# A change to a kernel

A Trainium2 kernel in raw Bass. Each change is traced through the code before it is run; then its result is given, and at the end why.

## The inputs

From the reference program:

~~~python
kernel_name = 'mk_seq_postln_d1_jaxref_r8_668b85'
~~~

The reference program's inputs, by name, type and shape:

~~~text
L0_attn_x: float32 [1, 2048, 128]
L0_attn_q_proj_weight: float32 [128, 128]
L0_attn_k_proj_weight: float32 [128, 128]
L0_attn_v_proj_weight: float32 [128, 128]
L0_attn_o_proj_weight: float32 [128, 128]
L0_ffn_ln1_w: float32 [128]
L0_ffn_ln1_b: float32 [128]
L0_ffn_w_qkv: float32 [128, 384]
L0_ffn_w_proj: float32 [128, 128]
L0_ffn_ln2_w: float32 [128]
L0_ffn_ln2_b: float32 [128]
L0_ffn_gate_w: float32 [128, 8]
L0_ffn_gate_b: float32 [8]
L0_ffn_w1: float32 [8, 128, 512]
L0_ffn_w2: float32 [8, 512, 128]
~~~

## The kernel

This version passes the check below. Parts that the changes do not touch are left out, as marked.

~~~python
from contextlib import ExitStack
import numpy as np
import concourse.bass as bass
from concourse import mybir
ALU = mybir.AluOpType
ACT = mybir.ActivationFunctionType
AX = mybir.AxisListType
F32 = mybir.dt.float32
BF16 = mybir.dt.bfloat16
F32R = mybir.dt.float32r
U32 = mybir.dt.uint32
I32 = mybir.dt.int32
S = 2048
D = 128
H = 16
DK = D // H
E = 8
# ... lines 18 to 20 left out
P = 128
NP = 2
ROWS = NP * NP * DK
BLK = 512
NB = S // BLK
TB = BLK // P
G = 4
HG = H // G
PAIRS = H // 2
SCALE = float(1.0 / np.sqrt(DK))
VW = DK + 1
NSUB = 32
# ... lines 33 to 38 stand in the diff
OVER = 72.0
BELOW = 66.0
TS = 32
NT = 24
ROUNDS = NT * TS // P
SORTED = NT * TS
UP_AT = (25, 31, 38, 44, 50, 57)
TURN_AT = (29, 36, 42, 48, 54, 61)
DOWN_AT = (33, 40, 46, 53, 59, 63)
SORTED_AT = (22, 23)
TANH_AT = {at + 1: r for r, at in enumerate(UP_AT)}
SLOTS = 3
# ... lines 51 to 61 left out
def run_list():
    found, t = [], 0
    for a in (1, 2):
        for qb in range(NB):
# ... lines 66 to 70 left out
            for g, k0, k1 in spans:
                found.append(dict(a=a, qb=qb, g=g, k0=k0, k1=k1, t0=t, at=at, n=len(found), closes=k1 == T, opens=k0 == 0,
                                  last=g == G - 1, turn=((a - 1) * NB + qb) * G + g))
# ... lines 74 to 80 left out
def side_order(up, turn, down):
    ops = [(at, name, r) for name, places in (("up", up), ("turn", turn), ("down", down)) for r, at in enumerate(places)]
    return [(SORTED_AT[n], "sorted", n) for n in range(2)] + sorted(ops)
IN_SHADE = side_order(UP_AT, TURN_AT, DOWN_AT)
AT_END = side_order(*(range(first, first + 6 * ROUNDS, 6) for first in (30, 38, 43)))
OPS = len(IN_SHADE)
def taken(b, name, r):
    if b < NB - 1:
        return b * OPS + 1 + [(n, q) for _, n, q in IN_SHADE].index((name, r))
    order = [(n, q) for _, n, q in AT_END]
    return b * OPS + sum(n != "up" for n, _ in order[:order.index((name, r)) + 1])
def issued(b, name, r):
    return b * OPS + 1 + [(n, q) for _, n, q in (IN_SHADE if b < NB - 1 else AT_END)].index((name, r))
# ... lines 94 to 96 left out
def build(nc, xT_d, x_d, wa_d, wo_d, wqkv_d, wproj_d, ln1w_d, ln1b_d, ln2w_d, ln2b_d, gw_d, gb_d,
          w1_d, w2_d, cos_d, sin_d, ident_d, blk_d, cmask_d, iota_d, kc_d, out_d):
    ctx = ExitStack()
    with ctx:
        def sb(name, shape, dt=F32):
            return ctx.enter_context(nc.sbuf_tensor(name, shape, dt))
        def sem(name):
            return ctx.enter_context(nc.semaphore(name))
        KA = sb("key_rows", [P, G * S], F32R)
        QA = sb("query_rows", [P, 2 * G * BLK], F32R)
        QS = sb("query_rows_apart", [P, P], F32R)
# ... lines 108 to 116 left out
        xn = sb("x_rows", [P, S // P, D])
        early = sb("early_late", [P, 3 * S])
        xT, cos, sin = (early[:, n * S:(n + 1) * S] for n in range(3))
        cmask = early[:, S:S + BLK + 3 * P]
        zsl = early[:, 0:SORTED].rearrange("p (r d) -> p r d", d=D)
        yS = zsl
        W2 = early[:, S:3 * S]
        wa = sb("w_attn1", [P, 5 * D])
        wo = sb("w_out1", [P, D])
        wqkv = sb("w_attn2", [P, 3 * D])
        wproj = sb("w_out2", [P, D])
        qa = sb("q_work", [P, BLK])
        qr = sb("q_rotated", [P, BLK])
        ka = sb("k_work", [P, BLK])
        kr = sb("k_rotated", [P, BLK])
# ... lines 132 to 137 stand in the diff
        tg = sqk[:, 0:4 * BLK].bitcast(F32).rearrange("p (n t) -> p n t", n=2)
        zb = sb("z_rows", [P, TB, D])
        att = sb("attn_rows", [P, TB, D])
        hT = sb("h_cols", [P, BLK])
        yb = wa[:, 0:TB * D].rearrange("p (i d) -> p i d", i=TB)
        xg = [early[:, 2 * BLK:3 * BLK], qa[:, :]]
        hTs2 = ka
        w1s = [stage[:, g, :] for g in range(4)]
        w2s = [stage[:, 4 + g, :] for g in range(3)] + [early[:, 3 * BLK:4 * BLK]]
        def w2_of(b, r):
            if b < NB - 1 or r % 2 == 0:
                return w2s
# ... lines 150 to 161 left out
        ident = sb("ident", [P, P])
        blkf = sb("blk_f", [P, H])
        blk = sb("blk", [P, H], BF16)
        before = sb("before", [P, P])
# ... lines 166 to 181 left out
        st = sb("ln_stats", [P, TB, 6])
# ... lines 183 to 199 left out
        ints = sb("slot_numbers", [P, 64], I32)
        dest, owner = ints[:, 0:TB], ints[0:1, 16:16 + NT]
        z_sorted = nc.dram_tensor("z_sorted", (SORTED, D), F32, kind="Internal").ap()
        y_sorted = nc.dram_tensor("y_sorted", (SORTED, D), F32, kind="Internal").ap()
        k_scratch = nc.dram_tensor("k_scratch", (2, NP, NP, DK, H, S), F32, kind="Internal").ap()
        q_scratch = nc.dram_tensor("q_scratch", (2, NP, NP, DK, H, S), F32, kind="Internal").ap()
        ps = ctx.enter_context(nc.psum_tensor("ps", [P, 8, BLK], F32))
        sums, ps7 = ps[:, 6, :], ps[:, 7, :]
        ps7r = ps7.rearrange("p (i d) -> p i d", i=TB)
        ld_a, ld_w, ld_x, ld_e, ld_c = (sem(n) for n in ("ld_a", "ld_w", "ld_x", "ld_e", "ld_cmask"))
        ld_b = [sem(f"ld_b{b}") for b in range(NB)]
        ld_m, ld_k, z_clear = sem("ld_m"), sem("ld_k"), sem("z_clear")
        init, zeros_set = sem("init"), sem("zeros_set")
        dch, pch = sem("dve_chain"), sem("pool_chain")
        S_set, exp, pv, evac_done, recip, pt, normed, cut_done = (
            sem(n) for n in ("scores", "exp", "values_mm", "sums_taken", "recip", "turned", "normed", "cut"))
        att_set, post_t, post_e, post_p, post_x = (sem(n) for n in ("att_set", "post_t", "post_e", "post_p", "post_x"))
        diag_set, bound_mm, bound_taken, ok_set, ok_mm, flag = (
            sem(n) for n in ("bound_diag_set", "bound_mm", "bound_taken", "ok_set", "ok_mm", "flag"))
        A = {}
        for a in (1, 2):
            s = {}
            for n in ("q_proj", "k_proj", "v_proj", "q_taken", "k_taken", "v_taken", "q_split", "k_split",
                      "sq_q", "sq_k", "nk_mm", "nk_max", "nq_mm", "nq_taken"):
                s[n] = sem(f"a{a}_{n}")
            for n in ("staged", "scored", "masked", "max", "exp", "turned", "copied", "summed", "unit", "att"):
                s["gen_" + n] = sem(f"a{a}_gen_{n}")
            A[a] = s
        k_out = [sem(f"k_out{b}") for b in range(NB)]
        q_out = [sem(f"q_out{b}") for b in range(NB)]
        k_rows = [sem(f"k_rows{b}") for b in range(NB)]
        k_early = [sem(f"k_rows_early{g}") for g in range(G)]
        k_late, mask_free, gen_passed = sem("k_rows_late"), sem("cmask_free"), sem("general_passed")
        q_rows = [sem(f"q_rows{n}") for n in range(2)]
        for n in ("k_sum", "q_sum", "q_cut"):
            A[1][n] = sem(f"a1_{n}")
        z, zT, hTs, kbd, low_mm, low_taken = (
            sem(n) for n in ("a2_z", "a2_zT", "a2_hT", "k_blockdiag_set", "low_mm", "low_taken"))
        m_z, m_zT, m_h, m_g, m_oh, m_rank, m_dest, m_owner = (
            sem(f"m_{n}") for n in ("z", "zT", "h", "g", "oh", "rank", "dest", "owner"))
        m_w1, m_w2, m_x = sem("m_w1_staged"), sem("m_w2_staged"), sem("m_x_taken")
        m_sent, m_sorted, m_side, m_taken, m_arg, m_tanh, m_hid, m_stored, m_back, m_out, m_done = (
            sem(f"m_{n}") for n in ("rows_sent", "rows_sorted", "side_mm", "side_taken", "tanh_arg", "tanh", "hid",
                                    "y_stored", "y_back", "out", "done"))
        def side_bank(b, k):
            return 7 if b < NB - 1 else 7 - k % 4
        def score_banks(t, p):
            at = 2 * ((2 * t + p) % SLOTS)
            return ps[:, at:at + 2, :]
        KAv = KA[:, :].rearrange("p (g t) -> p g t", g=G)
        QAv = QA[:, :].rearrange("p (s g t) -> p s g t", s=2, g=G)
        kaf, qaf = KAv.bitcast(F32), QAv.bitcast(F32)
        values_of = {1: V, 2: V2}
        Vv, V2v = (t[:, :].rearrange("p (k h w) -> p k h w", h=H, w=VW) for t in (V, V2))
# ... lines 254 to 263 left out
        def _(sp):
            sp.dma_start(wa[:, :], wa_d).then_inc(ld_a, 16)
            for b in range(NB):
# ... lines 267 to 270 left out
                if b == 0:
                    for t, s in ((blkf, blk_d), (ident, ident_d)):
# ... lines 273 to 283 left out
            def rows_in(rows, scratch, a, g0, g1, t0, t1, done):
                src = scratch[a - 1].rearrange("i j d (g f) t -> f (i j d) g t", f=HG)
                for f in range(HG):
                    sp.dma_start(rows[f * ROWS:(f + 1) * ROWS], src[f, :, g0:g1, t0:t1]).then_inc(done, 16)
# ... lines 288 to 312 left out
            sp.dma_start(xn[:, :, :], x_d.rearrange("(t p) d -> p t d", p=P)).then_inc(ld_x, 16)
            sp.dma_start(cmask, cmask_d).then_inc(ld_c, 16)
            sp.wait_ge(zeros_set, 1)
            for n in range(ROUNDS // 2):
                sp.dma_start(z_sorted[2 * n * P:2 * (n + 1) * P, :].rearrange("(r p) d -> p r d", p=P),
                             half[:, 0, 0:2 * D].rearrange("p (r d) -> p r d", d=D)).then_inc(z_clear, 16)
            def scored(a, b):
                sp.wait_ge(S_set, 2 * first_step(a, b + 1))
                sp.wait_ge(gen_passed, (a - 1) * NB + b + 1)
# ... lines 322 to 331 left out
            sp.wait_ge(gen_passed, NB)
# ... lines 333 to 350 left out
            def rows_out(b):
                sp.wait_ge(m_out, b + 1)
                sp.dma_start(out_d[b * BLK:(b + 1) * BLK, :].rearrange("(i p) d -> p i d", p=P),
                             xn[:, b * TB:(b + 1) * TB, :]).then_inc(m_done, 16)
# ... lines 355 to 364 left out
        def _(pe):
            def mm(out, l, r, start=True, stop=True):
                return nc.tensor.matmul(out, l, r, start=start, stop=stop, skip_group_check=True)
            def turned(out, rows, m=P):
                for i in range(TB):
                    last = nc.tensor.transpose(out[0:m, i * P:(i + 1) * P], rows(i), ident[:, :])
                return last
            def project1(b):
                s = A[1]
                pe.wait_ge(ld_b[b], 48)
                src = xT[:, b * BLK:(b + 1) * BLK]
                for n in (2, 3, 0, 1):
                    name = "q" if n < 2 else "k"
                    pe.wait_ge(s[name + "_taken"], b)
                    mm(ps[:, n, :], wa[:, n * D:(n + 1) * D], src).then_inc(s[name + "_proj"], 1)
                pe.wait_ge(s["v_taken"], b)
                for i in range(TB):
                    last = mm(ps[:, 4, i * D:(i + 1) * D], src[:, i * P:(i + 1) * P], wa[:, 4 * D:5 * D])
                last.then_inc(s["v_proj"], 1)
# ... lines 384 to 387 left out
            def project2_keys(b):
# ... lines 389 to 391 left out
                mm(ps7, wqkv[:, D:2 * D], hT[:, :]).then_inc(s["k_proj"], 1)
            def project2_queries(b):
# ... lines 394 to 396 left out
                mm(ps7, wqkv[:, 0:D], hT[:, :]).then_inc(s["q_proj"], 1)
            def project2_values(b):
# ... lines 399 to 401 left out
                for i in range(TB):
                    last = mm(ps[:, 7, i * D:(i + 1) * D], hT[:, i * P:(i + 1) * P], wqkv[:, 2 * D:3 * D])
                last.then_inc(s["v_proj"], 1)
            def key_norms(a, b):
# ... lines 406 to 414 left out
                mm(ps[0:H, 7, :], blk[:, :], sq[:, 1, :]).then_inc(s["nk_mm"], 1)
            def query_norms(a, b):
                s = A[a]
                if a == 1:
# ... lines 419 to 421 left out
                    for i in range(TB):
                        mm(ps[:, 5, i * H:(i + 1) * H], sq[:, 2, i * P:(i + 1) * P], blk[:, :])
# ... lines 424 to 427 left out
                mm(ps[0:H, 6 if a == 1 else 7, :], blk[:, :], sq[:, 0, :]).then_inc(s["nq_mm"], 1)
            def lows(b, i):
# ... lines 430 to 434 left out
                mm(ps7, sq[:, 2, i * P:(i + 1) * P], kblk[:, :]).then_inc(low_mm, 1)
            def bounds(a, *after):
# ... lines 437 to 439 left out
                mm(ps[:, 7, 0:H], onesf[0:H, :], kdg[:, :]).then_inc(bound_mm, 1)
            def count_ok(a, *after):
# ... lines 442 to 444 left out
                mm(ps[0:1, 7, 0:1], oks[:, 1:2], onesf[:, 0:1]).then_inc(ok_mm, 1)
# ... lines 446 to 454 left out
            def general(a, qb, steps):
# ... lines 456 to 462 left out
                with pe.If(bad[a] != 0):
                    pe.wait_ge(exp, 2 * steps + 2)
                    with pe.Fori(0, G) as g:
                        with pe.Fori(0, TB) as i:
                            with pe.Fori(0, HG) as hh:
                                pe.wait_ge(s["gen_staged"], g * (TB * HG) + i * HG + hh + (qb * units + 1))
                                for c in range(banks):
                                    last = mm(ps[:, c, :], QS[:, :], KA[:, bass.ds(g * S + c * BLK, BLK)])
                                last.then_inc(s["gen_scored"], 1)
                                for c in range(banks):
# ... lines 473 to 476 left out
                                    for j in range(TB):
                                        last = mm(ps[:, 4, 0:VW], gen_pT[:, j * P:(j + 1) * P],
                                                  vals[:, bass.ds(g * (HG * VW) + hh * VW + (c * TB + j) * H * VW, VW)],
                                                  c == j == 0, c == banks - 1 and j == TB - 1)
                                last.then_inc(s["gen_summed"], 1)
                    pe.wait_ge(s["gen_unit"], (qb + 1) * units)
            def scores(step):
                r, t = step["r"], step["t"]
                for p in range(2):
                    if 2 * t + p:
                        pe.wait_ge(exp, 2 * t + p)
                    for hh in range(2):
                        rows = slice((2 * p + hh) * ROWS, (2 * p + hh + 1) * ROWS)
                        last = mm(score_banks(t, p)[:, hh, step["lo"]:BLK],
                                  KAv[rows, r["g"], step["kt"] * P:(step["kt"] + 1) * P],
                                  QAv[rows, r["qb"] % 2, r["g"], step["lo"]:BLK])
                    last.then_inc(S_set, 1)
            def values(step, p):
# ... lines 495 to 501 left out
                for odd in range(2):
# ... lines 503 to 505 left out
                    for hh in range(2):
# ... lines 507 to 509 left out
                        src = Pr[:, t % KEPT, h, :].rearrange("k (j o q) -> k j o q", o=2, q=P)[:, first:, odd, :]
                        last = mm(sums[at:at + VW, 2 * p * P + first * P:2 * (p + 1) * P], w, src,
                                  start=step["start"] and p == 0, stop=step["stop"])
                last.then_inc(pv, 1)
            def turn(r, after):
# ... lines 515 to 519 left out
                turns[0] = r["turn"] + 1
# ... lines 521 to 523 left out
            def post_project(n):
                pe.wait_ge(post_e, n + 1)
                for i in range(TB):
                    last = mm(ps[:, 7, i * D:(i + 1) * D], attT[:, i * P:(i + 1) * P], (wo if n < NB else wproj)[:, :])
                last.then_inc(post_p, 1)
            def z_turn(b):
                turn_taken()
                pe.wait_ge(z, b + 1)
                turned(ps7, lambda i: zb[:, i, :]).then_inc(zT, 1)
            def m_turn(b):
                pe.wait_ge(m_z, b + 1)
                turned(ps7, lambda i: zb[:, i, :]).then_inc(m_zT, 1)
            def m_gate(b):
                pe.wait_ge(m_h, b + 1)
                for i in range(TB):
                    last = mm(ps[:, 7, i * E:(i + 1) * E], hT[:, i * P:(i + 1) * P], gw[:, :])
                last.then_inc(m_g, 1)
            def m_ranks(b):
                pe.wait_ge(m_oh, b + 1)
                mm(ps[:, 7, 0:(TB + 1) * E], onesf[:, :], small[:, 0:(TB + 1) * E], True, False)
                mm(ps[:, 7, 0:TB * E], before[:, :], oh[:, :, :].rearrange("p i e -> p (i e)"), False, True).then_inc(m_rank, 1)
            def side_free(b, k, needs=None):
# ... lines 546 to 549 left out
                for name, r in ([AT_END[k - 4][1:]] if k >= 4 else []) + ([needs] if needs else []):
                    if name == "up":
                        pe.wait_ge(m_x, r + 1)
                    else:
                        pe.wait_ge(m_taken, taken(b, name, r))
            def m_sorted_turn(b, k, n):
                pe.wait_ge(m_sorted, 16 * (b + 1))
                side_free(b, k)
                for r in range(4 * n, min(ROUNDS, 4 * n + 4)):
                    last = nc.tensor.transpose(ps[:, side_bank(b, k), r % 4 * P:(r % 4 + 1) * P], zsl[:, r, :], ident[:, :])
                last.then_inc(m_side, 1)
            def m_up(b, k, r, halves=(0, 1)):
                if 0 in halves:
                    pe.wait_ge(m_w1, 4 * (b * ROUNDS + r + 1))
                    side_free(b, k, ("sorted", 1))
                for n in halves:
                    c = slice(n * HID // 2, (n + 1) * HID // 2)
                    for g in range(4):
                        last = mm(ps[g * TS:(g + 1) * TS, side_bank(b, k), c], slots(4 * r + g), w1_of(b, r)[g][:, c])
                if 1 in halves:
                    last.then_inc(m_side, 1)
            def m_hid_turn(b, k, r):
                pe.wait_ge(m_hid, b * ROUNDS + r + 1)
                side_free(b, k)
                for c in range(TB):
                    last = nc.tensor.transpose(ps[:, side_bank(b, k), c * P:(c + 1) * P], xg[r % 2][:, c * P:(c + 1) * P], ident[:, :])
                last.then_inc(m_side, 1)
            def m_down(b, k, r, halves=(0, 1)):
                if 0 in halves:
                    pe.wait_ge(m_w2, 4 * (b * ROUNDS + r + 1))
                    side_free(b, k, ("turn", r))
                for c in (c for n in halves for c in (2 * n, 2 * n + 1)):
                    for g in range(4):
                        last = mm(ps[g * TS:(g + 1) * TS, side_bank(b, k), 0:D], hTs2[:, c * P + g * TS:c * P + (g + 1) * TS],
                                  w2_of(b, r)[g][:, c * P:(c + 1) * P], c == 0, c == TB - 1)
                if 1 in halves:
                    last.then_inc(m_side, 1)
            side_op = dict(sorted=m_sorted_turn, up=m_up, turn=m_hid_turn, down=m_down)
            def run(r, side, freed, old):
                mine = [run_step(r, n) for n in range(r["k1"] - r["k0"])]
                keys_there(r)
                for n, step in enumerate(mine):
# ... lines 592 to 597 left out
                    if n == TURN_STEP and old and old[-1]["r"]["closes"]:
                        turn(old[-1]["r"], next((c[1:] for c in reversed(freed) if c[0] < pos), None))
                    if n == TURN_STEP and r["last"]:
# ... lines 601 to 623 left out
            def side_of(a, qb):
# ... lines 625 to 628 left out
                if a == 2 and qb:
                    b = qb - 1
                    todo.update({10: [lambda: m_turn(b)], 11: [lambda: m_gate(b)], 13: [lambda: m_ranks(b)]})
                    for k, (at, name, r) in enumerate(IN_SHADE):
                        if name in ("up", "down"):
# ... lines 634 to 663 left out
                    pe.wait_ge(q_rows[qb % 2], RDMA * (2 * (a - 1) + qb // 2 + 1))
                    side, freed = side_of(a, qb), freed_in(a, qb)
                    for r in runs_in(a, qb):
                        mine = run(r, side, freed, mine)
            for p in range(2):
                values(mine[-2], p)
            values(mine[-1], 0)
            values(mine[-1], 1)
            turn(RUNS[-1], None)
            b = NB - 1
            post_turn(2 * NB - 1)
            post_project(2 * NB - 1)
# ... lines 676 to 681 stand in the diff
        def _(act):
            def exps(step):
                r, t, lo = step["r"], step["t"], step["lo"]
                for p in range(2):
                    act.wait_ge(pv, 2 * (t + LEAD - KEPT) + p + 1)
                    act.wait_ge(S_set, 2 * t + p + 1)
                    nc.scalar.activation(Pr[:, t % KEPT, 2 * p:2 * p + 2, lo:BLK], score_banks(t, p)[:, :, lo:BLK],
                                         ACT.Exp, bias=-SHIFT[r["a"]], scale=SCALE).then_inc(exp, 1)
            bad = {}
            def general(a, qb):
                s = A[a]
                banks, older = general_tiles(a, qb)
# ... lines 694 to 709 left out
            def attention(a, qb):
                for r in runs_in(a, qb):
                    for n in range(r["k1"] - r["k0"]):
                        exps(run_step(r, n))
                        if n == TURN_STEP and r["last"]:
                            general(a, qb)
                        if a == 2 and qb and r["at"] + n in TANH_AT:
                            tanh(qb - 1, TANH_AT[r["at"] + n])
            def tanh(b, r):
                act.wait_ge(m_arg, b * ROUNDS + r + 1)
                nc.scalar.activation(tg[:, r % 2, :], tg[:, r % 2, :], ACT.Tanh,
                                     scale=float(np.sqrt(2.0 / np.pi) * 0.044715)).then_inc(m_tanh, 1)
            def first_parts(b, name, work, p3, n):
# ... lines 723 to 726 left out
                nc.scalar.activation(rounded(p3, b), work[:, :], ACT.Copy)
                nc.scalar.activation(sq[:, n, :], work[:, :], ACT.Square).then_inc(s["sq_k" if n else "q_cut"], 1)
            act.wait_ge(init, 2)
            for b in range(NB):
                first_parts(b, "k", ka, k3, 1)
                first_parts(b, "q", qa, q3, 0)
                act.wait_ge(A[1]["v_proj"], b + 1)
                nc.scalar.activation(Vv[:, b * TB:(b + 1) * TB, :, 0:DK],
                                     ps[:, 4, :].rearrange("p (i h d) -> p i h d", i=TB, h=H),
                                     ACT.Copy).then_inc(A[1]["v_taken"], 1)
            for a in (1, 2):
                for qb in range(NB):
                    attention(a, qb)
            b = NB - 1
            def stage_up(r):
                for g in range(4):
                    e = act.value_load(owner[0:1, 4 * r + g:4 * r + g + 1], min_val=0, max_val=E - 1)
                    nc.scalar.activation(w1_of(b, r)[g], W1[:, bass.ds(e * HID, HID)], ACT.Copy).then_inc(m_w1, 1)
# ... lines 745 to 760 stand in the diff
            def link(ins):
                chain[0] += 1
                ins.then_inc(pch, 1)
                pool.wait_ge(pch, chain[0])
            def split1(b):
                s = A[1]
                pool.wait_ge(s["k_taken"], b + 1)
                nc.gpsimd.tensor_tensor(ka[:, :], ka[:, :], kr[:, :], ALU.add).then_inc(s["k_sum"], 1)
                pool.wait_ge(s["q_taken"], b + 1)
                nc.gpsimd.tensor_tensor(qa[:, :], qa[:, :], qr[:, :], ALU.add).then_inc(s["q_sum"], 1)
                pool.wait_ge(s["sq_k"], b + 1)
                nc.gpsimd.tensor_tensor(k3[:, b, 1, :], ka[:, :], k3[:, b, 0, :], ALU.subtract).then_inc(s["k_split"], 1)
# ... lines 773 to 781 left out
            def row_out(b, i):
                nc.gpsimd.indirect_dma_start(out=z_sorted, out_offset=bass.IndirectOffsetOnAxis(ap=dest[:, i:i + 1], axis=0),
                                             in_=zb[:, i, :], in_offset=None).then_inc(m_sent, 16)
            def pace(step):
                pool.wait_ge(exp, 2 * step)
            def experts(b):
                pool.wait_ge(m_dest, b + 1)
                if b == 0:
                    pool.wait_ge(z_clear, 16 * ROUNDS // 2)
                row_out(b, 0)
                if b == NB - 1:
                    for i in range(1, TB):
                        row_out(b, i)
                pool.wait_ge(m_owner, b + 1)
                if b == 0:
                    pool.wait_ge(ld_m, 16 * (1 + E))
                    for n in range(NB):
                        pool.wait_ge(k_out[n], 64)
                for r in range(ROUNDS):
                    mine = [pool.value_load(owner[0:1, t:t + 1], min_val=0, max_val=E - 1) for t in range(4 * r, 4 * r + 4)]
                    if b < NB - 1:
                        if r == 0:
                            row_out(b, 1)
                        else:
# ... lines 806 to 829 stand in the diff
            pool.sem_inc(init, 1)
            pool.sem_inc(pv, 2 * LEAD)
            pool.sem_inc(exp, 2)
            for b in range(NB):
                split1(b)
            link(nc.gpsimd.memset(V2[:, :], 1.0))
            pool.sem_inc(init, 1)
            for b in range(NB):
                pool.wait_ge(A[1]["v_taken"], b + 1)
            for qb in range(NB):
                for r in runs_in(1, qb):
                    for i in range(TB):
                        cut(run_step(r, qb * TB + i))
# ... lines 843 to 845 left out
        def _(dve):
            chain = [0]
            def link(ins):
                chain[0] += 1
                ins.then_inc(dch, 1)
                dve.wait_ge(dch, chain[0])
            tt, ts, copy = nc.vector.tensor_tensor, nc.vector.tensor_scalar, nc.vector.tensor_copy
            def mark(ins, s, n):
                ins.then_inc(s, 1)
                dve.wait_ge(s, n)
            def rsqrt(y, v, h, t, turns):
                link(ts(y.bitcast(I32), v.bitcast(I32), -0.5, 1597463007.0, ALU.mult, ALU.add))
                link(ts(h, v, -0.5, None, ALU.mult))
                for _ in range(turns):
                    link(tt(t, y, y, ALU.mult))
                    link(tt(t, t, h, ALU.mult))
                    link(nc.vector.scalar_tensor_tensor(out=y, in0=t, scalar=1.5, in1=y, op0=ALU.add, op1=ALU.mult))
            def layernorm(dst, src):
# ... lines 864 to 869 stand in the diff
                v, y, h, t = (nw[:, n, :] for n in range(4))
                link(ts(v, mv[:, :, 1], EPS, None, ALU.add))
                rsqrt(y, v, h, t, 3)
                for i in range(TB):
                    ins = ts(dst[:, i, :], src[:, i, :], mv[:, i, 0:1], nw[:, 1, i:i + 1], ALU.subtract, ALU.mult)
                return ins
            def rotate1(b):
                s = A[1]
                c = slice(b * BLK, (b + 1) * BLK)
                dve.wait_ge(ld_b[b], 48)
                dve.wait_ge(s["k_proj"], 2 * b + 2)
                dve.wait_ge(s["k_split"], b)
                tt(ka[:, :], ps[:, 2, :], cos[:, c], ALU.mult)
                tt(kr[:, :], ps[:, 3, :], sin[:, c], ALU.mult).then_inc(s["k_taken"], 1)
                dve.wait_ge(s["q_proj"], 2 * b + 2)
                dve.wait_ge(s["q_split"], b)
                tt(qa[:, :], ps[:, 0, :], cos[:, c], ALU.mult)
                tt(qr[:, :], ps[:, 1, :], sin[:, c], ALU.mult).then_inc(s["q_taken"], 1)
            def norms1(b):
# ... lines 889 to 891 left out
                tt(sq[:, 2, :], q3[:, b, 0, :], k3[:, b, 0, :], ALU.mult).then_inc(s["sq_q"], 1)
                take_key_norms(1, b)
                take_query_norms(1, b)
            def take_key_norms(a, b):
# ... lines 896 to 899 left out
                if b:
                    link(tt(kmx[:, 0:1], kmx[:, 0:1], kmx[:, 1:2], ALU.max))
            def take_query_norms(a, b):
# ... lines 903 to 908 left out
                if b:
                    link(tt(qmx[:, 0:1], qmx[:, 0:1], qmx[:, 1:2], ALU.max))
            def bound(a):
                u, y, h, t = (bw[:, m:m + 1] for m in range(4))
                link(ts(u, qmx[:, 0:1], kmx[:, 0:1], 1e-20, ALU.mult, ALU.add))
                rsqrt(y, u, h, t, 2)
                link(tt(u, u, y, ALU.mult))
                ts(kdg[:, :], ident[0:H, 0:H], u, 1.03, ALU.mult, ALU.mult).then_inc(diag_set, 1)
                dve.wait_ge(bound_mm, a)
                mark(ts(small_u[:, :], ps[:, 7, 0:H], (SHIFT[a] + OVER) / SCALE, None, ALU.is_le), bound_taken, a)
            def check(a):
# ... lines 920 to 922 left out
                link(tt(oks[:, 0:1], oks[:, 0:1], oks[:, 2:3], ALU.mult))
                ts(oks[:, 1:2], oks[:, 0:1], -1.0, 1.0, ALU.mult, ALU.add).then_inc(ok_set, 1)
# ... lines 925 to 928 left out
            def general(a, qb):
# ... lines 930 to 935 left out
                with dve.If(bad[a] != 0):
                    if a == 1:
                        dve.wait_ge(ld_c, 16)
                    dve.wait_ge(z_clear, 16 * ROUNDS // 2)
                    dve.wait_ge(ld_k, 16)
                    dve.wait_ge(q_rows[qb % 2], RDMA * (2 * (a - 1) + qb // 2 + 1))
                    with dve.Fori(0, G) as g:
                        with dve.Fori(0, TB) as i:
                            with dve.Fori(0, HG) as hh:
                                unit = g * (TB * HG) + i * HG + hh
                                chained = unit * each + qb * units * each
                                ts(QS[:, :], QA[:, bass.ds(g * BLK + i * P + qb % 2 * G * BLK, P)].bitcast(F32),
                                   of_head[:, bass.ds(hh, 1)], None, ALU.mult).then_inc(s["gen_staged"], 1)
                                dve.wait_ge(s["gen_scored"], unit + (qb * units + 1))
                                if a == 1:
                                    tt(ps[:, banks - 1, :], ps[:, banks - 1, :], cmask[:, bass.ds(i * -P + 3 * P, BLK)], ALU.add
# ... lines 952 to 962 left out
                                ts(gen_att[:, bass.ds(i * D + g * (HG * DK) + hh * DK, DK)], ps[:, 4, 0:DK], gen_rec[:, 0:1], None,
                                   ALU.mult).then_inc(s["gen_unit"], 1)
                    dve.wait_ge(s["gen_unit"], (qb + 1) * units)
                dve.sem_inc(gen_passed, 1)
# ... lines 967 to 972 left out
            def evac(r):
# ... lines 974 to 976 left out
                elif r["closes"]:
                    ins = tt(accs[:, :], sums, half[:, r["g"], :], ALU.add)
                else:
                    ins = copy(half[:, r["g"], :], sums)
                ins.then_inc(evac_done, 1)
            def norm(n):
# ... lines 983 to 986 left out
                for p in range(2):
                    o = att[:, :, (g * HG + 2 * p) * DK:(g * HG + 2 * p + 2) * DK].rearrange("q i (h d) -> q i h d", h=2)
                    ins = tt(o, v[:, p, :, :, 0:DK], rec[:, p].unsqueeze(3).to_broadcast([P, TB, 2, DK]), ALU.mult)
                ins.then_inc(normed, 1)
            def post(n):
                qb = n % NB
                dve.wait_ge(post_t, n + 1)
                copy(attT[:, :], ps7).then_inc(post_e, 1)
                dve.wait_ge(post_p, n + 1)
                xb = xn[:, qb * TB:(qb + 1) * TB, :]
                if n == 0:
                    dve.wait_ge(ld_x, 16)
                mark(tt(xb if n < NB else yb[:, :, :], xb, ps7r, ALU.add), post_x, n + 1)
            def rows_to_h(b, due):
                xb = xn[:, b * TB:(b + 1) * TB, :]
                link(layernorm(xb, xb))
                due(11)
                y, v, h, t = (nw[:, n, :] for n in (1, 4, 5, 6))
                link(tt(v, y, y, ALU.mult))
                link(tt(v, v, mv[:, :, 1], ALU.mult))
                link(ts(v, v, EPS, None, ALU.add))
                rsqrt(y, v, h, t, 3)
                for i in range(TB):
                    ins = ts(zb[:, i, :], xb[:, i, :], y[:, i:i + 1], None, ALU.mult)
                ins.then_inc(z, 1)
            def split2(b, due):
# ... lines 1013 to 1016 left out
                ts(hT[:, :], ps7, ln[:, 0:1], ln[:, 1:2], ALU.mult, ALU.add).then_inc(hTs, 1)
# ... lines 1018 to 1028 left out
                tt(k3[:, b, 1, :], ka[:, :], k3[:, b, 0, :], ALU.subtract).then_inc(s["k_split"], 1)
                tt(sq[:, 1, :], ka[:, :], ka[:, :], ALU.mult).then_inc(s["sq_k"], 1)
# ... lines 1031 to 1039 left out
                tt(sq[:, 0, :], qa[:, :], qa[:, :], ALU.mult).then_inc(s["sq_q"], 1)
                tt(q3[:, b, 1, :], qa[:, :], q3[:, b, 0, :], ALU.subtract).then_inc(s["q_split"], 1)
                if b == 0:
                    tt(kblk[:, :].rearrange("p (h t) -> p h t", h=H),
# ... lines 1044 to 1054 left out
            def route(b):
                xb = xn[:, b * TB:(b + 1) * TB, :]
                layernorm(zb, yb).then_inc(m_z, 1)
                dve.wait_ge(m_zT, b + 1)
                ts(hT[:, :], ps7, ln[:, 2:3], ln[:, 3:4], ALU.mult, ALU.add).then_inc(m_h, 1)
                link(tt(xb, xb, yb[:, :, :], ALU.add))
                dve.wait_ge(m_g, b + 1)
                link(tt(lg[:, :, :], ps[:, 7, 0:TB * E].rearrange("p (i e) -> p i e", i=TB),
                        gb[:, :].unsqueeze(1).to_broadcast([P, TB, E]), ALU.add))
                for i in range(TB):
                    ins = nc.vector.max(mx8[:, i, :], lg[:, i, :])
                link(ins)
                for i in range(TB):
                    ins = nc.vector.max_index(ix8[:, i, :], mx8[:, i, :], lg[:, i, :])
                link(ins)
                link(copy(ixf[:, :], ix8[:, :, 0]))
                for i in range(TB):
                    ins = ts(oh[:, i, :], iota[:, :], ixf[:, i:i + 1], None, ALU.is_equal)
                link(ins)
                if b == 0:
                    dve.wait_ge(ld_k, 16)
                    link(nc.vector.memset(cum[:, 0, :], 0.0))
                for i in range(TB):
                    ins = tt(cum[:, i + 1, :], cum[:, i, :], oh[:, i, :], ALU.add)
                    if i < TB - 1:
                        link(ins)
                ins.then_inc(m_oh, 1)
                dve.wait_ge(m_rank, b + 1)
                count = ps[:, 7, TB * E:(TB + 1) * E]
                marks = wide[:, 0:E * BLK // TS].rearrange("p (e k) -> p e k", e=E)
                link(tt(marks, count.unsqueeze(2).to_broadcast([P, E, BLK // TS]),
                        fills.unsqueeze(1).to_broadcast([P, E, BLK // TS]), ALU.is_gt))
                link(nc.vector.tensor_reduce(ntile, marks, AX.X, ALU.add))
                sums_of = wide[:, 0:2 * E * E].rearrange("p (a e) -> p a e", e=E)
                link(tt(sums_of, ntile.unsqueeze(1).to_broadcast([P, 2 * E, E]), tri, ALU.mult))
                link(nc.vector.tensor_reduce(ends, sums_of, AX.X, ALU.add))
                link(tt(place, ps[:, 7, 0:TB * E].rearrange("p (i e) -> p i e", e=E),
                        ends[:, 0:E].unsqueeze(1).to_broadcast([P, TB, E]), ALU.add))
                link(tt(place, place, oh[:, :, :], ALU.mult))
                link(nc.vector.tensor_reduce(destf, place, AX.X, ALU.add))
                mark(copy(dest, destf), m_dest, b + 1)
                passed = wide[:, 0:NT * E].rearrange("p (t e) -> p t e", e=E)
                link(tt(passed, ends[:, E:2 * E].unsqueeze(1).to_broadcast([P, NT, E]),
                        numbers.unsqueeze(2).to_broadcast([P, NT, E]), ALU.is_le))
                link(nc.vector.tensor_reduce(tilef, passed, AX.X, ALU.add))
                mark(ts(owner, tilef[0:1, :], float(E - 1), None, ALU.min), m_owner, b + 1)
            def gelu_arg(b, r):
                x, t = xg[r % 2], tg[:, r % 2, :]
                if b < NB - 1:
                    link(tt(t, x, x, ALU.mult))
                nc.vector.scalar_tensor_tensor(out=t, in0=t, scalar=1.0 / 0.044715, in1=x, op0=ALU.add, op1=ALU.mult
                                               ).then_inc(m_arg, 1)
            def gelu(b, r):
                dve.wait_ge(m_tanh, b * ROUNDS + r + 1)
                x, t = xg[r % 2], tg[:, r % 2, :]
                nc.vector.scalar_tensor_tensor(out=x, in0=t, scalar=1.0, in1=x, op0=ALU.add, op1=ALU.mult
# ... lines 1111 to 1120 stand in the diff
                        continue
                    n = taken(b, name, r)
                    dve.wait_ge(m_side, issued(b, name, r))
                    side = ps[:, side_bank(b, k), :]
                    if name == "sorted":
                        c = sorted_cols(r)
                        mark(ts(c, side[:, 0:c.shape[1]], ln[:, 2:3], ln[:, 3:4], ALU.mult, ALU.add), m_taken, n)
                    elif name == "up":
                        mark(copy(xg[r % 2], side), m_taken, n)
                        gelu_arg(b, r)
                    elif name == "turn":
                        mark(copy(hTs2[:, :], side), m_taken, n)
                    else:
                        mark(ts(yS[:, r, :], side[:, 0:D], 0.5, None, ALU.mult), m_taken, n)
# ... lines 1135 to 1141 stand in the diff
            def attention(a, qb):
                events = []
                for r in runs_in(a, qb):
                    end = r["at"] + r["k1"] - r["k0"]
                    events.append((end + 1, lambda r=r: evac(r)))
                    if r["closes"] and not r["last"]:
                        events.append((end + TURN_STEP, lambda r=r: norm(r["turn"])))
                    if r["last"]:
                        events.append((r["at"] + TURN_STEP, lambda: general(a, qb)))
                events.sort(key=lambda e: e[0])
                def due(step):
                    while events and events[0][0] <= step:
# ... lines 1154 to 1164 left out
                elif a == 1 or qb == 0:
                    if n == NB:
                        dve.wait_ge(z_clear, 16 * ROUNDS // 2)
                        link(ts(before[:, :], cmask[:, 3 * P:4 * P], 0.0, None, ALU.is_lt))
                        dve.sem_inc(mask_free, 1)
                    due(10)
                    rows_to_h(n - 1, due)
                    split2(n - 1, due)
                    if n == NB:
                        due(BOUND2_AT)
                        bound(2)
                        check(2)
# ... lines 1177 to 1187 stand in the diff
                due(S)
            nc.vector.memset(half[:, 0, 0:2 * D], 0.0).then_inc(zeros_set, 1)
            nc.vector.memset(sums, 0.0)
            link(nc.vector.memset(onesf[:, :], 1.0))
            dve.wait_ge(ld_w, 32)
            copy(blk[:, :], blkf[:, :]).then_inc(init, 1)
            rotate1(0)
            norms1(0)
            rotate1(1)
            for b in range(1, NB):
                if b + 1 < NB:
                    rotate1(b + 1)
                norms1(b)
            dve.wait_ge(ld_e, 16 * 10)
            dve.wait_ge(init, 3)
            for a in (1, 2):
                for qb in range(NB):
                    attention(a, qb)
            norm(2 * NB * G - 1)
            settled(2, NB - 1)
# ... lines 1208 to 1219 stand in the diff
    def by_column(w, swapped=False):
        w = np.asarray(w).reshape(D, H, DK // 2, 2)
        return (w[:, :, :, ::-1] if swapped else w).reshape(D, H, DK).transpose(0, 2, 1).reshape(D, D)
    x = inputs["L0_attn_x"].reshape(S, D)
    wq = np.asarray(inputs["L0_attn_q_proj_weight"]).T
    wk = np.asarray(inputs["L0_attn_k_proj_weight"]).T
    wv = np.asarray(inputs["L0_attn_v_proj_weight"]).T
    wqkv = np.asarray(inputs["L0_ffn_w_qkv"])
    inv = (1.0 / THETA ** (np.arange(0, DK, 2, dtype=np.float32) / np.float32(DK))).astype(np.float32)
    ang = np.arange(S, dtype=np.float32)[None, :] * inv[:, None]
    c, s = np.cos(ang).astype(np.float32), np.sin(ang).astype(np.float32)
    cos = np.repeat(np.repeat(c, 2, axis=0), H, axis=0)
    sin = np.repeat(np.stack([-s, s], axis=1).reshape(DK, S), H, axis=0)
    p = np.arange(P)
    given = dict(
        xT=np.asarray(x).T, x=x,
        wa=np.concatenate([by_column(wq), by_column(wq, True), by_column(wk), by_column(wk, True), wv], axis=1),
        wo=np.asarray(inputs["L0_attn_o_proj_weight"]).T,
        wqkv=np.concatenate([by_column(wqkv[:, 0:D]), by_column(wqkv[:, D:2 * D]), wqkv[:, 2 * D:]], axis=1),
# ... lines 1239 to 1243 left out
        cos=cos, sin=sin, ident=np.eye(P, dtype=np.float32),
# ... lines 1245 to 1247 left out
        kc=np.concatenate([np.tile(np.concatenate([
            TS * np.tril(np.ones((E, E)), -1).ravel(), np.tril(np.ones((E, E))).ravel(),
            TS * np.arange(BLK // TS), np.arange(NT), np.zeros(2 * P - 2 * E * E - BLK // TS - NT - HG)]).astype(np.float32), (P, 1)),
            (p[:, None] // ROWS == np.arange(HG)[None, :]).astype(np.float32)], axis=1),
# ... lines 1252 to 1262 left out
~~~

## The check

Each version is built for the chip and then run in the instruction-level simulator with its race detector on. The run must end, and the outputs must be finite and agree with the reference within bounds. A version can fail by a data race, a semaphore race, a deadlock, NaN or inf, wrong values, a read of memory that it has not written, or a refusal by the build. The simulator fills memory that was never written with NaN and refuses most reads of bytes that still belong to an earlier tile.

## Change 1, to the kernel above

~~~diff
--- before.py
+++ after.py
@@ -33,6 +33,7 @@
 LOWS = H * NSUB // P
 LEAD = 4
 KEPT = 3
+WARM = 8
 OLD = (NB - 1) * TB
 RDMA = 16 * HG
 SHIFT = {1: 0.0, 2: 58.0}
@@ -132,6 +133,7 @@
         accs, attT = qr, kr
         half = sb("sums_so_far", [P, 2, BLK])
         gen_p, gen_pT, gen_att = half[:, 0, :], half[:, 1, :], kr
+        yback = half[:, 0, :].rearrange("p (i d) -> p i d", i=TB)
         sqk = sb("squares_blockdiag", [P, 3 * BLK + H * NSUB], BF16)
         sq = sqk[:, 0:3 * BLK].rearrange("p (n t) -> p n t", n=3)
         kblk = sqk[:, 3 * BLK:]
@@ -676,6 +678,8 @@
             m_turn(b)
             m_gate(b)
             m_ranks(b)
+            for n in range(WARM):
+                mm(ps[:, 0, :], ident[:, :], attT[:, :])
             for k, (_, name, r) in enumerate(AT_END):
                 side_op[name](b, k, r)
         @block.scalar
@@ -745,16 +749,14 @@
             act.wait_ge(m_owner, NB)
             for r in range(4):
                 stage_up(r)
-            for r in range(ROUNDS + 1):
-                if r < ROUNDS:
-                    k = [q[1:] for q in AT_END].index(("up", r))
-                    act.wait_ge(m_side, issued(b, "up", r))
-                    nc.scalar.activation(xg[r % 2], ps[:, side_bank(b, k), :], ACT.Copy)
-                    nc.scalar.activation(tg[:, r % 2, :], ps[:, side_bank(b, k), :], ACT.Square).then_inc(m_x, 1)
-                if r:
-                    tanh(b, r - 1)
-                if 1 <= r < ROUNDS - 3:
-                    stage_up(r + 3)
+            for r in range(ROUNDS):
+                k = [q[1:] for q in AT_END].index(("up", r))
+                act.wait_ge(m_side, issued(b, "up", r))
+                nc.scalar.activation(xg[r % 2], ps[:, side_bank(b, k), :], ACT.Copy)
+                nc.scalar.activation(tg[:, r % 2, :], ps[:, side_bank(b, k), :], ACT.Square).then_inc(m_x, 1)
+                tanh(b, r)
+                if r < ROUNDS - 4:
+                    stage_up(r + 4)
         @block.gpsimd
         def _(pool):
             chain = [0]
@@ -806,24 +808,23 @@
                             pool.wait_ge(m_side, issued(b, "up", r - 1))
                         for g, e in enumerate(mine):
                             nc.gpsimd.tensor_copy(w1s[g], W1[:, bass.ds(e * HID, HID)]).then_inc(m_w1, 1)
-                        if r == 0:
-                            row_out(b, 2)
+                            if r == 0 and g % 2:
+                                row_out(b, 2 + g // 2)
                     ago = 1 if b < NB - 1 else 2
                     if r >= ago:
                         pool.wait_ge(m_side, issued(b, "down", r - ago))
                     for g, e in enumerate(mine):
                         nc.gpsimd.tensor_copy(w2_of(b, r)[g], W2[:, bass.ds(e * HID, HID)]).then_inc(m_w2, 1)
-                    if r == 0 and b < NB - 1:
-                        row_out(b, 3)
                 for r0, r1 in ((0, 4), (4, ROUNDS)):
                     pool.wait_ge(m_taken, taken(b, "down", r1 - 1))
                     nc.gpsimd.dma_start(y_sorted[r0 * P:r1 * P, :].rearrange("(r p) d -> p r d", p=P), yS[:, r0:r1, :]
                                         ).then_inc(m_stored, 16)
                 pool.wait_ge(m_stored, 32 * (b + 1))
+                pool.wait_ge(gen_passed, NB + min(b + 2, NB))
                 for i in range(TB):
                     if b < NB - 2:
                         pace(first_step(2, b + 2) + 1 + i)
-                    nc.gpsimd.indirect_dma_start(out=zb[:, i, :], out_offset=None, in_=y_sorted,
+                    nc.gpsimd.indirect_dma_start(out=yback[:, i, :], out_offset=None, in_=y_sorted,
                                                  in_offset=bass.IndirectOffsetOnAxis(ap=dest[:, i:i + 1], axis=0)).then_inc(m_back, 16)
             link(nc.gpsimd.memset(V[:, :], 1.0))
             link(nc.gpsimd.memset(oks[:, :], 0.0))
@@ -864,6 +865,8 @@
                 for i in range(TB):
                     ins = nc.vector.bn_stats(st[:, i, :], src[:, i, :])
                 link(ins)
+                return normalize(dst, src)
+            def normalize(dst, src):
                 for i in range(TB):
                     ins = nc.vector.bn_aggr(mv[:, i, :], st[:, i, :])
                 link(ins)
@@ -1111,10 +1114,12 @@
                                                ).then_inc(m_hid, 1)
             def experts(b, order, due):
                 for k, (at, name, r) in enumerate(order):
-                    if name == "turn":
+                    if name == "turn" and b < NB - 1:
                         due(at - 1)
                         gelu(b, r)
                     due(at)
+                    if b == NB - 1 and (name, r) in [("up", n) for n in range(1, ROUNDS)] + [("turn", ROUNDS - 1)]:
+                        gelu(b, r - 1 if name == "up" else r)
                     if name == "up" and b == NB - 1:
                         dve.wait_ge(m_x, r + 1)
                         gelu_arg(b, r)
@@ -1135,7 +1140,7 @@
             def add_experts(b):
                 xb = xn[:, b * TB:(b + 1) * TB, :]
                 dve.wait_ge(m_back, 16 * TB * (b + 1))
-                link(tt(xb, xb, zb[:, :, :], ALU.add))
+                link(tt(xb, xb, yback, ALU.add))
             def finish(b):
                 xb = xn[:, b * TB:(b + 1) * TB, :]
                 layernorm(xb, xb).then_inc(m_out, 1)
@@ -1177,11 +1182,10 @@
                         due(OK2_AT)
                         take_ok(2)
                 else:
-                    if qb >= 2:
-                        add_experts(qb - 2)
                     route(qb - 1)
                     due(17)
                     if qb >= 2:
+                        add_experts(qb - 2)
                         finish(qb - 2)
                     due(19)
                     experts(qb - 1, IN_SHADE, due)
@@ -1208,12 +1212,18 @@
             post(2 * NB - 1)
             at_once = lambda step: None
             b = NB - 1
+            route(b)
             add_experts(b - 1)
-            route(b)
             finish(b - 1)
             experts(b, AT_END, at_once)
-            add_experts(b)
-            finish(b)
+            for i in range(TB):
+                row = xn[:, b * TB + i, :]
+                dve.wait_ge(m_back, 16 * (TB * b + i + 1))
+                link(tt(row, row, yback[:, i, :], ALU.add))
+                last = nc.vector.bn_stats(st[:, i, :], row)
+            link(last)
+            xb = xn[:, b * TB:(b + 1) * TB, :]
+            normalize(xb, xb).then_inc(m_out, 1)
 def kernel(**inputs):
     import concourse.bacc as _bacc
     from concourse.bass_utils import run_bass_kernel_spmd as _run
~~~

### Trace

1. The hunks in order.
- Adds `WARM = 8`.
- Adds `yback`, a view of `half[:, 0, :]`, which is also `gen_p`.
- PE tail: eight matmuls of `ident` and `attT` into PSUM bank 0.
- ACT tail: `tanh(b, r)` moves into its own round and staging becomes `stage_up(r + 4)` for r < 2 (`m_x`, `m_arg`, `m_tanh`, `m_w1`, `xg`, `tg`).
- Pool: `row_out` 2 and 3 move between the w1 copies; the gathers write `yback` instead of `zb` after a new `gen_passed` wait.
- DVE: `layernorm` is split; the tail `gelu` moves to the next "up".
- DVE: `add_experts` reads `yback` and moves after `route`, in the loop and in the tail.
- The last block's addition becomes four row additions with `m_back` waits of 16 each.

2. Warm matmuls. Does bank 0 still have a reader, or is `attT` unset? The last `values` and `turn` follow the exponentials, `post_project` waited for `post_e`, and tail side banks are `7 - k % 4`, that is 7, 6, 5, 4. Output is 512 fp32, one bank. `attT` is `kr`, which the tail does not rewrite in printed lines. Closed.

3. ACT tail, ROUNDS = 24*32/128 = 6. `AT_END` has ups at 30, 36, 42, 48, 54, 60, turns at 38, 44, ..., 68 and downs at 43, ..., 73.
- r=0: ACT waits for up 0, gives `m_x` relative 1, and waits for `m_arg` 1. DVE at up 0 waits `m_x` 1 and runs `gelu_arg(0)`. Then `tanh` 0 and `stage_up(4)`.
- r=1: DVE at up 1 runs `gelu(0)` before waiting for the second `m_x`. PE turn 0 then has `m_hid` 1.
- r=2: ACT rewrites `xg[0]` and `tg[0]` after up 2's `m_side`. PE issued turn 0 before up 2, turn 0 waited for `m_hid` 1, and PE matmuls complete in program order. Both old uses are over.
- r=5: up 5 runs `gelu(4)`, turn 5 runs `gelu(5)`. All six are covered, with no cycle.
- `stage_up(5)` now follows up 1 rather than up 2. `w1_of` is left out for these rounds; staging four rounds first fits four buffer sets, so no fault is claimed.

4. Pool `row_out`: for r=0, g=1 gives 2 + 0 and g=3 gives 2 + 1. Together with rows 0 and 1, every block sends four rows, once each. `zb` is rewritten by `route(b+1)` only after DVE finished block b's experts, which depend on `m_sorted`. The line that ties `m_sorted` to `m_sent` is left out, but is unchanged.

5. `yback` bytes. Could attention or the general path still hold them? For b=0 the new wait is `gen_passed` >= 4 + 2 = 6, after `general(2, 1)`; b=1 needs 7; b=2 and b=3 need 8, the total of eight increments. `general` is due in each last run, which does not depend on that block's gather, so the wait can be met. The split spans are left out; `half` holds only g 0 and 1, and the printed lines give no later non-closing run. The previous `yback` is read by `add_experts(b-1)`, linked before `experts(b)`, whose `m_taken` the pool needs before gather b. Closed.

6. The moved `add_experts`. What else did its `m_back` wait protect before `route`? The pool gather uses `IndirectOffsetOnAxis(ap=dest[:, i:i + 1], axis=0)`, and `dest` is a single buffer, `ints[:, 0:TB]`. `route` rewrites it with `mark(copy(dest, destf), m_dest, b + 1)`.
- Before the change, in qb=2: DVE waited `m_back` >= 64, so all four gathers of block 0 were complete, then `route(1)` overwrote `dest`.
- After it: `route(1)` runs first, writes `dest`, gives `m_dest` 2, and only afterwards waits `m_back` >= 64.

7. Does something else order gather 0 before that copy? The pool gathers wait for `pace(first_step(2, 2) + 1 + i)`, which is `exp` from ACT: this sets an earliest time for them, not a latest. Route waits for `m_zT`, `m_g` and `m_rank`. PE gives these after `m_z`, `m_h` and `m_oh`, all from DVE itself. PE's side positions 10, 11 and 13 advance with `exp`, not with anything the pool does after its gathers. The pool's next wait is `m_dest` >= 2, the wrong direction. No printed line carries gather completion, or even gather issue, to DVE before the copy. Steps 1 to 4 preceding step 13 is usual timing only.

8. The same at the tail. Gather 2 has no pace; it waits for `m_stored` >= 96 and `gen_passed` >= 8. DVE goes from `post(7)` into `route(3)`, which rewrites `dest`, then `add_experts(2)` waits `m_back` >= 192. The gathers still have the `y_sorted` stores to wait for. A late gather would use block 3's slots on block 2's results. The hazard is reopened at b=1, 2 and 3.

9. The last block's row waits. Gathers 12 to 15 are issued back to back, all with `.then_inc(m_back, 16)`. DVE waits for 208, 224, 240, 256. The Trainium skill's page on DMA bandwidth and descriptors says a DMA's increments come from engines that finish independently, so two DMAs in flight on one semaphore can meet an intermediate wait before the first has landed. At 208, eight increments may come from row 0 and eight from row 1; `yback[:, 0, :]` may then be read while being written. Only 256 is sound. This is a second fault, of semaphore kind, reached only at the very end.

10. `normalize` in the tail: each row's addition is linked before its `bn_stats`, the last statistic is linked, and `mv` follows. The four rows fill `st` for i 0 to 3, so the split itself gives the same calculation.

11. Forecast. The schedule around the ACT tail and the new `half` alias should hold. The first fault met is the overwrite of `dest` in `route(1)`, unordered with the pool's gather of block 0 that reads it; this lack of ordering exists on every schedule. The shared `m_back` counts come later. A data race is the likeliest first report, with a semaphore race as the alternative.

Verdict before the run: it fails with a data race (chance of passing: 12 in 100).

### Result

The version failed with a data race.

~~~text
RaceCondition: Single-core race (core 0)
WRITE(slot_numbers) without proper synchronization with prior op READ(slot_numbers) that updates m_y_back to 16, but this WRITE only waited on m_y_back >= 0.
Prior Instruction I-14411 :  PL DMACopy out=[dt.float32@sums_so_far_set:[[1024, 128], [1, 128]]] in=[dt.float32@y_sorted_set:[[128, 768], [1, 128]], dt.int32@slot_numbers_set:[[64, 128], [1, 1]], R[Pool_last_index_14409]] queue=qPoolDynamic mode=Copy oob_is_err=True cce_op=AluOpType.bypass single_packet=False ant_dge_precooked=False  update:S[m_y_back]+=16
Current Instruction I-17891 : DVE TensorCopy wait:S[dve_chain]>=235 out=[dt.int32@slot_numbers_set:[[64, 128], [1, 4]]] in=[dt.float32@row_low_set+128:[[256, 128], [1, 4]]]  update:S[m_dest]++1
~~~

## Trying a fix

Steps 6 and 7 found it: I-14411 is a block 0 gather reading `slot_numbers`, I-17891 is `copy(dest, destf)`, unordered by `m_back`. `route` must wait before that copy. Step 9's shared counts need one semaphore per row in the last block.

~~~diff
--- before.py
+++ after.py
@@ -241,4 +241,5 @@
             sem(f"m_{n}") for n in ("z", "zT", "h", "g", "oh", "rank", "dest", "owner"))
         m_w1, m_w2, m_x = sem("m_w1_staged"), sem("m_w2_staged"), sem("m_x_taken")
+        m_row = [sem(f"m_y_row{i}") for i in range(TB)]
         m_sent, m_sorted, m_side, m_taken, m_arg, m_tanh, m_hid, m_stored, m_back, m_out, m_done = (
             sem(f"m_{n}") for n in ("rows_sent", "rows_sorted", "side_mm", "side_taken", "tanh_arg", "tanh", "hid",
@@ -826,5 +827,6 @@
                         pace(first_step(2, b + 2) + 1 + i)
                     nc.gpsimd.indirect_dma_start(out=yback[:, i, :], out_offset=None, in_=y_sorted,
-                                                 in_offset=bass.IndirectOffsetOnAxis(ap=dest[:, i:i + 1], axis=0)).then_inc(m_back, 16)
+                                                 in_offset=bass.IndirectOffsetOnAxis(ap=dest[:, i:i + 1], axis=0)
+                                                 ).then_inc(m_back if b < NB - 1 else m_row[i], 16)
             link(nc.gpsimd.memset(V[:, :], 1.0))
             link(nc.gpsimd.memset(oks[:, :], 0.0))
@@ -1096,4 +1098,6 @@
                 link(tt(place, place, oh[:, :, :], ALU.mult))
                 link(nc.vector.tensor_reduce(destf, place, AX.X, ALU.add))
+                if b:
+                    dve.wait_ge(m_back, 16 * TB * b)
                 mark(copy(dest, destf), m_dest, b + 1)
                 passed = wide[:, 0:NT * E].rearrange("p (t e) -> p t e", e=E)
@@ -1219,5 +1223,5 @@
             for i in range(TB):
                 row = xn[:, b * TB + i, :]
-                dve.wait_ge(m_back, 16 * (TB * b + i + 1))
+                dve.wait_ge(m_row[i], 16)
                 link(tt(row, row, yback[:, i, :], ALU.add))
                 last = nc.vector.bn_stats(st[:, i, :], row)
~~~

Before `route(b)` rewrites `dest`, all `64 * b` increments of earlier gathers have arrived. Those gathers need earlier expert results and `gen_passed`, not this `m_dest`, so no cycle appears. Each last row then has its own full count of 16. Four more semaphores are a small risk, as is a left-out wait for `m_back` at 256. A hidden fault in the left-out staging buffers or the `half` alias weighs more. Chance of passing: 81 in 100.

The patched version passed the check.

The run confirms that both kinds of wait end. The try's argument against a cycle did not name `pace`, on which the gathers of blocks 0 and 1 also wait; the run shows that this wait ends too. The version was not run on a chip. The patch cures the `dest` fault. It gives up overlap of block b-1's gathers with the end of `route(b)`, since `dest` is one buffer. "need one semaphore per row" is too strong: a single wait for 256 also suffices, losing the row overlap. The row semaphores were not tested alone. The forecast's remarks on left-out lines were guesses.

## Why change 1 failed

The deciding rule comes from the code and the message: a rewrite of a buffer must be ordered after the DMAs that still read it, here by a wait for their full increments. Before the change, `add_experts(qb - 2)` did that wait ahead of `route(qb - 1)`, and the tail had the same order. On a chip the order is equally missing: a late gather would fetch rows by the next block's slots. `pace` only delays a gather, so it gives no such order; how often the usual timing would hide the fault was not measured.

The trace in hindsight. The forecast was right, by the right cause. Step 6 decided it, and step 7 excluded other orderings.

One small slip, step 1: "move between the w1 copies". Row 3 follows the fourth copy (g = 3); only row 2 lies between copies.

Step 9's shared count is in the failing code, but the run stopped earlier, so no run reported it. In the patched version each row has its own `m_row[i]`, waited for at its full 16.

Step 3 on `w1_of` and step 5 on later runs rested on left-out lines; the patched version keeps both and passes.

To carry over. When a wait on DMA completion moves below other work, list every buffer the DMA reads or writes, its offset table included. Check that no work now ahead of the wait rewrites what the DMA reads or touches what it writes, unless something else orders the two.
